# A change to a kernel

A Trainium2 kernel in raw Bass. Each change is traced through the code before it is run; then its result is given, and at the end why.

## The inputs

The reference program's inputs, by name, type and shape:

~~~text
x: float32 [2, 1024, 256]
ctx_1024: float32 [2, 77, 256]
mask_BxS2_bk0: bool [2, 77]
mask_Bx1xS2_if1: int32 [2, 1, 77]
L0_xattn_g1: float32 [256]
L0_xattn_b1: float32 [256]
L0_xattn_g2: float32 [256]
L0_xattn_b2: float32 [256]
L0_xattn_Wq: float32 [256, 1024]
L0_xattn_Wkv: float32 [256, 2048]
L0_xattn_Wout: float32 [1024, 256]
L0_ffn_gate_w: float32 [8, 256]
L0_ffn_expert_bias: float32 [8]
L0_ffn_w_up: float32 [8, 352, 256]
L0_ffn_w_down: float32 [8, 256, 352]
L0_ffn_shared_w_up: float32 [352, 256]
L0_ffn_shared_w_down: float32 [256, 352]
L1_xattn_Wq: float32 [256, 256]
L1_xattn_Wk: float32 [256, 256]
L1_xattn_Wv: float32 [256, 256]
L1_xattn_Wo: float32 [256, 256]
L1_ffn_w_gate: float32 [768, 256]
L1_ffn_w_up: float32 [768, 256]
L1_ffn_w_down: float32 [256, 768]
~~~

## The kernel

This version passes the check below. Parts that the changes do not touch are left out, as marked.

~~~python
from contextlib import ExitStack
import concourse.bass as bass
from concourse import mybir
ALU = mybir.AluOpType
ACT = mybir.ActivationFunctionType
AX = mybir.AxisListType
F32 = mybir.dt.float32
# ... lines 8 to 13 stand in the diff
P = 128
B = 2
S = 1024
C = 77
CP = C + 1
D = 256
KT = D // P
NT = B * S // P
TB = 512
NTB = B * S // TB
EPS = 1e-5
MASKED = -1e30
class Alloc:
    def __init__(self, nc, stack, tag):
        self.nc, self.stack, self.tag = nc, stack, tag
        self.sems = []
        stack.callback(self.clear)
# ... lines 31 to 34 left out
    def sb(self, name, shape, dt=F32):
        return self.stack.enter_context(self.nc.sbuf_tensor(f"{self.tag}_{name}", shape, dt))
    def ps(self, name, shape, dt=F32):
        return self.stack.enter_context(self.nc.psum_tensor(f"{self.tag}_{name}", shape, dt))
    def sem(self, name):
        self.sems.append(self.nc.alloc_semaphore(f"{self.tag}_{name}"))
        return self.sems[-1]
def f32(ap):
    return ap.bitcast(F32)
def norm_phase(nc, tag, x, ident, yt, yh, yl, prefetch, load=None, twice=None, stats=None):
    with ExitStack() as stack:
        al = Alloc(nc, stack, tag)
        y = al.sb("y", [P, NT, D])
        SLOTS = NT + B
        CONTEXT = NT
        taken = stats is not None
        stats = stats if taken else al.sb("stats", [P, SLOTS, 6])
        mv = al.sb("mv", [P, SLOTS, 2])
        rstd = al.sb("rstd", [P, SLOTS])
# ... lines 54 to 80 left out
        GT = 4
# ... lines 82 to 84 left out
        def _(sp):
            if load:
                x_dram, ident_dram = load
                for g in range(GROUPS):
                    tiles = slice(g * GT % (NT // B), g * GT % (NT // B) + GT)
# ... lines 90 to 101 left out
        if yh is not None:
            @block.gpsimd
            def _(pool):
                for bank in range(BANKS):
                    pool.wait_ge(yh_done, bank + 1)
                    cols = slice(bank * 2 * P, (bank + 1) * 2 * P)
                    nc.gpsimd.tensor_tensor(yl[:, :, cols], yt[:, :, cols], f32(yh[:, :, cols]), ALU.subtract)
        @block.vector
        def _(dve):
# ... lines 111 to 113 left out
            def moments(src, rows, slot, first, count):
                nonlocal tiles
                if not taken:
                    for t in range(count):
                        nc.vector.bn_stats(stats[0:rows, slot + t, :], src[0:rows, first + t, :]).then_inc(stats_done, 1)
# ... lines 119 to 123 left out
            def normalise(dst, src, rows, slot, first, count, done):
# ... lines 125 to 127 left out
                part = rstd[0:rows, slot:slot + count]
                nc.vector.reciprocal(part, part).then_inc(rstd_done, 1)
                dve.wait_ge(rstd_done, rounds)
                for t in range(count):
                    nc.vector.tensor_scalar(dst[0:rows, first + t, :], src[0:rows, first + t, :],
                                            mv[0:rows, slot + t, 0:1], rstd[0:rows, slot + t:slot + t + 1],
                                            ALU.subtract, ALU.mult).then_inc(done, 1)
# ... lines 135 to 155 left out
        def _(act):
            rounds = 0
            def root(rows, slot, count):
# ... lines 159 to 162 left out
                nc.scalar.activation(rstd[0:rows, slot:slot + count], mv[0:rows, slot:slot + count, 1], ACT.Sqrt,
                                     bias=eps[0:rows, 1:2] if second else eps[0:rows, 0:1],
                                     scale=1.0 + EPS if second else 1.0).then_inc(std_done, 1)
            def leave(bank):
                act.wait_ge(turned, bank + 1)
                cols = slice(bank * 2 * P, (bank + 1) * 2 * P)
                for dst in (yt, yh):
                    if dst is None:
                        continue
                    if twice:
                        for k in range(KT):
                            last = nc.scalar.activation(dst[:, k, cols], ptr[bank % 4][:, k, :], ACT.Identity,
                                                        bias=par[:, 3, k:k + 1], scale=par[:, 2, k:k + 1])
                    else:
                        last = nc.scalar.activation(dst[:, :, cols], ptr[bank % 4][:, :, :], ACT.Copy)
                    last.then_inc(yt_done if dst is yt else yh_done, 1)
# ... lines 179 to 184 left out
            for g in range(GROUPS):
# ... lines 186 to 189 left out
                if twice and g == 1:
                    act.wait_ge(cturned, 1)
                    act.wait_ge(cpad, 1)
                    for k in range(KT):
                        nc.scalar.activation(ct[:, k, :, 0:C], pct[:, k, :, 0:C], ACT.Identity,
                                             bias=par[:, 1, k:k + 1], scale=par[:, 0, k:k + 1]).then_inc(ct_done, 1)
# ... lines 196 to 219 left out
def value_phase(nc, raw, w_in, wraw, wrest, wqk_in, yh, yl, ctx_h, ctx_l, v_dram):
    with ExitStack() as stack:
        al = Alloc(nc, stack, "val")
# ... lines 223 to 260 left out
        def _(dve):
            dve.sem_inc(v_dve, 2)
# ... lines 263 to 265 left out
            nc.vector.tensor_tensor(wl[:, :, :], raw[:, :, :], f32(wh[:, :, :]), ALU.subtract).then_inc(w_split, 1)
# ... lines 267 to 280 left out
        def _(act):
            act.sem_inc(v_act, 2)
            def stationary(g, i):
                col = (g * 2 + i) * P
                cols = slice(col, col + P) if isinstance(g, int) else ds(col, P)
                nc.scalar.activation(zs[i][:, 0, :, :], f32(yh[:, :, :])[:, :, cols], ACT.Copy)
                nc.scalar.activation(zs[i][:, 1, :, :], f32(yl[:, :, :])[:, :, cols], ACT.Copy).then_inc(z_ready, 1)
            def move(g, first, last):
                for i in range(2):
# ... lines 290 to 294 left out
                    nc.scalar.activation(vs[i][:, TB:2 * TB], pv[i][1][:, :], ACT.Copy).then_inc(v_act, 1)
# ... lines 296 to 301 left out
            for b in range(B):
                act.wait_ge(mm_done, NT + b + 1 + 1)
                act.wait_ge(stored[b], NT // 2 * 16)
                nc.scalar.activation(vs[b][0:C, TB:2 * TB], pv[b][1][0:C, :], ACT.Copy).then_inc(v_act, 1)
        @block.tensor
        def _(pe):
            pe.sem_inc(mm_done, 1)
            pe.wait_ge(w_split, 2)
            def tile(i, rows, high, low):
                for n in range(2):
                    cols = slice(n * TB, (n + 1) * TB)
# ... lines 313 to 333 left out
def unit_order(j):
# ... lines 335 to 338 left out
    first = [s[0], *m[0:2], s[1], *m[2:4], s[2], *m[4:6], *k[0], s[3], *m[6:8], s[4], *m[8:10], ("sum", 0), *v[0:4]]
# ... lines 340 to 342 left out
def attention_phase(nc, wraw, wrest, par_in, wout, mask, mask_cols, yh, yl, ctx_h, ctx_l, v_dram, x, ident):
# ... lines 344 to 359 left out
    with ExitStack() as stack:
        al = Alloc(nc, stack, "att")
# ... lines 362 to 373 left out
        QUARTER = P // 4
# ... lines 375 to 445 left out
        def _(pool):
# ... lines 447 to 451 left out
            pool.sem_inc(acc_done, PSLOTS)
            with pool.Fori(0, PAIRS) as p:
                for j in range(UNITS):
                    u = p * UNITS + j
                    a = acc[j % 2]
                    for t in range(1, NKT):
# ... lines 458 to 461 left out
                        if t == 1:
                            nc.gpsimd.tensor_tensor(a[:, :, :], probs[(j * NKT) % PSLOTS][:, :, :], slot[:, :, :],
                                                    ALU.add).then_inc(acc_done, 2)
                        else:
                            pool.wait_ge(acc_done, n + PSLOTS)
                            nc.gpsimd.tensor_tensor(a[0:rows, :, :], a[0:rows, :, :], slot[0:rows, :, :],
                                                    ALU.add).then_inc(acc_done, 1)
        @block.scalar
        def _(act):
            act.sem_inc(exp_done, 2)
            act.sem_inc(o_copied, 1)
            act.wait_ge(par_in, 16 * 4)
            def weights(p):
                for dst, src in ((wh, wraw), (wl, f32(wrest[:, :, :, :]))):
                    for s in range(2):
                        last = nc.scalar.activation(dst[:, :, s, :], src[:, :, s, ds(p * P, P)], ACT.Copy,
                                                    scale=0.125 if s == 0 else 1.0)
                last.then_inc(wh_done, 1)
            def high(kind, i, n, bank, kslot):
# ... lines 481 to 483 left out
                nc.scalar.activation(dst, side[bank][:, 0:w], ACT.Copy).then_inc(high_done, 1)
# ... lines 485 to 490 left out
            with act.Fori(0, PAIRS) as p:
                for j in range(UNITS):
                    u = p * UNITS + j
                    n = first_job[j]
                    def exponentials(t):
# ... lines 496 to 504 left out
                        else:
                            nc.scalar.activation(dst, src, ACT.Exp, bias=mcol[0:C, j // 2:j // 2 + 1]).then_inc(exp_done, 1)
                    for kind, i in orders[j]:
                        if kind == "s":
                            exponentials(i)
                            if j == 1 and i == 1:
                                act.wait_ge(side_ready, p * JOBS + (PRO + last_out[0] + 1))
                                nc.scalar.activation(wop[:, :].unsqueeze(1), wo[:, ds(p, 1), :], ACT.Copy).then_inc(wop_done, 1)
# ... lines 513 to 520 left out
                    nc.scalar.activation(o_raw[:, :], po[:, :], ACT.Copy).then_inc(o_copied, 1)
        @block.vector
        def _(dve):
# ... lines 524 to 529 left out
            nc.vector.tensor_scalar(mcol[0:C, :], mcol_u[0:C, :], 1.0, -MASKED, ALU.subtract,
                                    ALU.mult).then_inc(init_dve, 1)
            dve.wait_ge(kept, 1)
            nc.vector.tensor_scalar(drop[:, :, :], keep[:, :, :], -1.0, 1.0, ALU.mult, ALU.add).then_inc(kept, 1)
            for con in (ctx_h, ctx_l):
                nc.vector.tensor_tensor(con[:, :, :, :], f32(con[:, :, :, :]),
                                        keep[:, :, :].unsqueeze(1).to_broadcast([P, KT, B, CP]),
                                        ALU.mult).then_inc(kept, 1)
            dve.wait_ge(kept, 4)
            for con, lat in ((ctx_h, yh), (ctx_l, yl)):
                for k in range(KT):
                    for b in range(B):
                        nc.vector.scalar_tensor_tensor(
                            out=con[:, k, b, :], in0=drop[:, b, :], scalar=f32(lat[:, k, b * S:b * S + 1]),
                            in1=f32(con[:, k, b, :]), op0=ALU.mult, op1=ALU.add).then_inc(ctx_done, 1)
            def job(kind, i, n, slot, highs, kslot, units):
# ... lines 546 to 577 left out
                else:
                    dve.wait_ge(high_done, highs + 1)
                    w = CP if (kind, i) == ("k", 2) else TB
                    high, low = (qh[i % 2], ql[i % 2]) if kind == "q" else (kh[kslot], kl[kslot])
                    cols = slice(0, w) if kind == "q" else slice(i * TB, i * TB + w)
# ... lines 583 to 609 left out
        def _(pe):
            pe.sem_inc(pv_done, PSLOTS)
            pe.wait_ge(wh_done, 1)
            PARTS = ((wh, yh, ctx_h), (wh, yl, ctx_l), (wl, yh, ctx_h))
            def job(kind, i, slot, unit, kslot, pslot, units):
# ... lines 615 to 642 left out
                elif kind == "sum":
                    pe.wait_ge(acc_done, units * NKT + PSLOTS)
                    for h in range(2):
                        for half in range(2):
                            part = slice((2 * h + half) * QUARTER, (2 * h + half + 1) * QUARTER)
# ... lines 648 to 756 left out
def experts_phase(nc, a, yt, yh, yl, x, ident, stats):
    with ExitStack() as stack:
        al = Alloc(nc, stack, "moe")
# ... lines 760 to 787 left out
        first = al.sb("first", [P, NT])
# ... lines 789 to 836 left out
        GT = NT // NTB
# ... lines 838 to 861 left out
        def _(pool):
            nc.gpsimd.memset(ones[:, :], 1.0)
            nc.gpsimd.memset(f32(wrow[:, :]), 0.0).then_inc(zeroed, 1)
            for bank in range(2 * NTB):
                pool.wait_ge(yh_done, bank + 1)
                cols = slice(bank * 2 * P, (bank + 1) * 2 * P)
# ... lines 868 to 874 left out
        def _(act):
            def root(g):
                act.wait_ge(var_done, g + 1)
                nc.scalar.activation(rstd[:, g * GT:(g + 1) * GT], mv[:, g * GT:(g + 1) * GT, 1], ACT.Sqrt,
                                     bias=eps[:, :]).then_inc(std_done, 1)
            def leave(g):
                for i in range(2):
                    bank = 2 * g + i
                    act.wait_ge(nturned, bank + 1)
                    cols = slice(bank * 2 * P, (bank + 1) * 2 * P)
# ... lines 885 to 935 left out
        def _(dve):
            steps = 0
            def link(instruction):
                nonlocal steps
                steps += 1
                instruction.then_inc(chain, 1)
                dve.wait_ge(chain, steps)
# ... lines 943 to 949 left out
            def normalise(g):
                dve.wait_ge(std_done, g + 1)
                part = rstd[:, g * GT:(g + 1) * GT]
# ... lines 953 to 957 left out
            def add(tile, bank):
# ... lines 959 to 1007 left out
            for i in range(NTB):
                dve.wait_ge(w_high, i + 1)
                cols = slice(i * TB, (i + 1) * TB)
                nc.vector.tensor_tensor(wrow[LOW_ROW:LOW_ROW + E, cols], wt_banks[i][0:E, :], f32(wrow[0:E, cols]),
                                        ALU.subtract).then_inc(w_low, 1)
            shared_add(3)
            dve.wait_ge(yt_done, 2 * NTB)
            def weigh(n):
# ... lines 1016 to 1019 left out
                nc.vector.tensor_tensor(routed[n % 2][:, :, :], yt[:, :, tb * TB:(tb + 1) * TB],
                                        pw[n % 2][:, :].unsqueeze(1).to_broadcast([P, KT, TB]),
                                        ALU.mult).then_inc(in_ready, 1)
            def square(n):
# ... lines 1024 to 1026 left out
                nc.vector.tensor_tensor(t[0:HR[2], 2, :], t[0:HR[2], 2, :], t[0:HR[2], 2, :],
                                        ALU.mult).then_inc(sq_done, 1)
# ... lines 1029 to 1050 left out
        def _(pe):
# ... lines 1052 to 1065 left out
            def gate(g):
# ... lines 1067 to 1072 left out
                cols = slice(g * TB, (g + 1) * TB)
# ... lines 1074 to 1196 left out
def narrow_attention_phase(nc, inputs, transfers, yt, yh, yl, x, ident, stats, ffn_weights, ffn_w_in):
    c_in, w_in, head, parity, mask_i, par_in, ctx_in = inputs
    with ExitStack() as stack:
        al = Alloc(nc, stack, "nar")
# ... lines 1201 to 1262 left out
        GT = NT // NTB
# ... lines 1264 to 1274 left out
        def _(pool):
# ... lines 1276 to 1279 left out
            for bank in range(2 * NTB):
                pool.wait_ge(yh_done, bank + 1)
                cols = slice(bank * 2 * P, (bank + 1) * 2 * P)
                nc.gpsimd.tensor_tensor(yl[:, :, cols], yt[:, :, cols], f32(yh[:, :, cols]),
                                        ALU.subtract).then_inc(yl_done, 1)
            for n in range(NT):
                p = pr[n % 2][:, 0:HC].rearrange("p (h c) -> p h c", c=C)
                pool.wait_ge(inv_done, n + 1)
                nc.gpsimd.tensor_tensor(p, p, tot[n % 2][:, :].unsqueeze(2).to_broadcast([P, H1, C]),
                                        ALU.mult).then_inc(norm_done, 1)
        @block.scalar
        def _(act):
            def leave(g):
                for bank in (2 * g, 2 * g + 1):
                    act.wait_ge(nturned, bank + 1)
                    cols = slice(bank * 2 * P, (bank + 1) * 2 * P)
                    src = turn_bank(bank).rearrange("p (k q) -> p k q", k=KT)
                    nc.scalar.activation(yt[:, :, cols], src, ACT.Copy).then_inc(yt_done, 1)
                    nc.scalar.activation(yh[:, :, cols], src, ACT.Copy).then_inc(yh_done, 1)
            def queries(i):
# ... lines 1300 to 1302 left out
                nc.scalar.activation(qt[:, m, block_of * TB:(block_of + 1) * TB], src, ACT.Copy,
                                     scale=0.25).then_inc(q_done, 1)
# ... lines 1305 to 1308 left out
            def turn(n):
# ... lines 1310 to 1312 left out
                dst, cols = prt[n // 2 % 2], slice(n % 2 * P, (n % 2 + 1) * P)
                nc.scalar.activation(dst[:, 0:8, cols], ptr[:, 0:2, :, :].rearrange("p a b q -> p (a b) q"), ACT.Copy)
                nc.scalar.activation(dst[:, 8:NC, cols], ptr[:, 2, 0:NC - 8, :], ACT.Copy).then_inc(prt_done, 1)
            def values_out(m):
# ... lines 1317 to 1319 left out
                nc.scalar.activation(ot[:, :, :], po[:, :].rearrange("p (k q) -> p k q", k=KT), ACT.Copy).then_inc(ot_done, 1)
            act.wait_ge(eps_set, 1)
            act.wait_ge(var_done, 1)
            nc.scalar.activation(rstd[:, :], mv[:, :, 1], ACT.Sqrt, bias=eps[:, :]).then_inc(std_done, 1)
            act.wait_ge(ct_turned, 1)
            nc.scalar.activation(ct[:, :, :, :], ps[:, 0, 0:KT * B * C].rearrange("p (k b c) -> p k b c", k=KT, b=B),
                                 ACT.Copy).then_inc(ct_done, 1)
            leave(0)
            for i in range(4):
                act.wait_ge(kv_ready, i + 1)
                nc.scalar.activation((kt, vt)[i // 2][:, i % 2, :, :],
                                     ps[:, i, 0:B * C].rearrange("p (b c) -> p b c", b=B), ACT.Copy).then_inc(kv_done, 1)
# ... lines 1332 to 1336 left out
            for g in range(VGROUPS):
# ... lines 1338 to 1340 left out
                nc.scalar.activation(vbd[:, 4 * g:4 * g + count, :], src, ACT.Copy).then_inc(vbd_done, 1)
# ... lines 1342 to 1354 left out
        def _(dve):
            steps = 0
            def link(instruction):
                nonlocal steps
                steps += 1
                instruction.then_inc(prep, 1)
                dve.wait_ge(prep, steps)
            def normalise(g):
                for t in range(g * GT, (g + 1) * GT):
                    nc.vector.tensor_scalar(y[:, t, :], x[:, t, :], mv[:, t, 0:1], rstd[:, t:t + 1],
                                            ALU.subtract, ALU.mult).then_inc(z_done, 1)
# ... lines 1366 to 1376 left out
            nc.vector.tensor_tensor(wq_l[:, :, :], w_in[:, 0, :, :], f32(wq_h[:, :, :]), ALU.subtract).then_inc(wq_split, 1)
# ... lines 1378 to 1397 left out
            dve.sem_inc(wq_chain, 1)
            dve.wait_ge(ffn_w_in, 16 * 3)
            dve.wait_ge(padded, 1)
            def add(m):
                dve.wait_ge(o_ready, m + 1)
                dst = x[:, 2 * m:2 * m + 2, :].rearrange("p o d -> p (o d)")
                nc.vector.tensor_tensor(dst, po[:, :], dst, ALU.add).then_inc(x_done, 1)
# ... lines 1405 to 1407 left out
            for n in range(NT):
# ... lines 1409 to 1431 left out
                nc.vector.tensor_reduce(tot[n % 2][:, :], pr[n % 2][:, 0:HC].rearrange("p (h c) -> p h c", c=C), AX.X,
                                        ALU.add).then_inc(tot_done, 1)
# ... lines 1434 to 1440 left out
        def _(pe):
# ... lines 1442 to 1545 left out
            for g in range(VGROUPS):
# ... lines 1547 to 1549 left out
                for at, (b, e) in enumerate(TURNS[4 * g:4 * g + 4]):
# ... lines 1551 to 1569 left out
FF = 768
FT = FF // P
BLOCK = 32
ACT_MAX = 2.0 ** 15 - 1.0
W_MAX = 2.0 ** 3 - 1.0
SIG_STEPS = 65536.0
ROUND = 1.5 * 2.0 ** 23
FLOOR = 1e-12
QUANT_STEPS = 7
def quantise_step(nc, dve, weights, half, step, wscale, winv, wq_chain):
    W = FT * D // 2
    NB = W // BLOCK
    n, k = step // QUANT_STEPS, step % QUANT_STEPS
    part = weights[:, n, ds(half * W, W)].rearrange("p (b i) -> p b i", i=BLOCK)
    dve.wait_ge(wq_chain, half * (3 * QUANT_STEPS) + (step + 1))
    if k == 0:
        last = nc.vector.tensor_reduce(wscale[:, :], part, AX.X, ALU.max, apply_absolute_value=True)
    elif k == 1:
        last = nc.vector.tensor_scalar(wscale[:, :], wscale[:, :], 1.0 / W_MAX, FLOOR, ALU.mult, ALU.max)
    elif k == 2:
        last = nc.vector.reciprocal(winv[:, :], wscale[:, :])
    elif k in (3, 6):
        factor = winv if k == 3 else wscale
        last = nc.vector.tensor_tensor(part, part, factor[:, :].unsqueeze(2).to_broadcast([P, NB, BLOCK]), ALU.mult)
    elif k == 4:
        last = nc.vector.tensor_scalar(part, part, ROUND, ROUND, ALU.add, ALU.subtract)
    else:
        last = nc.vector.tensor_scalar(part, part, W_MAX, None, ALU.min)
    last.then_inc(wq_chain, 1)
def quantised_ffn_phase(nc, weights, yt, xh, xl, x, ident, out):
    with ExitStack() as stack:
        al = Alloc(nc, stack, "ffn")
        gate = al.sb("gate", [P, FT, B * S])
        upv = al.sb("upv", [P, FT, B * S])
        wt_h = [al.sb(f"wt_h{i}", [P, KT, FF], F32R) for i in range(2)]
        wt_l = [al.sb(f"wt_l{i}", [P, KT, FF], F32R) for i in range(2)]
        peak = al.sb("peak", [P, 5, NTB * FT])
# ... lines 1607 to 1614 stand in the diff
        oh, ol = ([y[:, i, 0:FT * 2 * P].rearrange("p (t w) -> p t w", t=FT) for i in range(2)] for y in (xh, xl))
        pm = [al.ps(f"pm{i}", [P, TB]) for i in range(8)]
        chain = al.sem("chain")
        w_turned = al.sem("w_turned")
        w_high = al.sem("w_high")
        w_low = al.sem("w_low")
        peaks = al.sem("peaks")
        peak_all = al.sem("peak_all")
        scaled = al.sem("scaled")
# ... lines 1624 to 1647 stand in the diff
        y_done = al.sem("y_done")
        stored = al.sem("stored")
# ... lines 1650 to 1664 stand in the diff
                dst = out[b].rearrange("(h t p) d -> h p t d", p=P, h=2)
                for h in range(2):
                    n = 2 * b + h
                    sp.wait_ge(y_done, 2 * (n + 1))
                    sp.dma_start(dst[h], x[:, 4 * n:4 * n + 4, :]).then_inc(stored, 16)
            sp.wait_ge(stored, 64)
        @block.gpsimd
        def _(pool):
            def over_partitions(n):
                pool.wait_ge(peaks, n + 1)
                nc.gpsimd.partition_all_reduce(scale[:, n:n + 1], peak1[:, n:n + 1], P, RMAX).then_inc(peak_all, 1)
# ... lines 1676 to 1694 stand in the diff
        @block.scalar
        def _(act):
            act.sem_inc(up_out, FT)
            done = 0
            for n, (dst, count) in enumerate(((wt_h[0], 3), (wt_h[1], 3), (wd, 3))):
                for i in range(count):
                    done += 1
                    act.wait_ge(w_turned, done)
                    src = pm[(done - 1) % 8]
                    if n < 2:
                        for k in range(KT):
                            last = nc.scalar.activation(dst[:, k, i * 2 * P:(i + 1) * 2 * P],
                                                        src[:, k * 2 * P:(k + 1) * 2 * P], ACT.Copy)
                    else:
                        last = nc.scalar.activation(dst[:, 2 * i:2 * i + 2, :].rearrange("p t d -> p (t d)"),
                                                    src[:, :], ACT.Copy)
                    last.then_inc(w_high, 1)
            def leave(dst, base, tb, t):
                cols = slice(tb * TB, (tb + 1) * TB) if isinstance(tb, int) else ds(tb * TB, TB)
                act.wait_ge(up_ready, tb * FT + (base + t + 1))
                nc.scalar.activation(dst[:, t:t + 1, cols], pm[t][:, :].unsqueeze(1), ACT.Copy,
                                     scale=scale[:, X:X + 1]).then_inc(up_out, 1)
            act.wait_ge(scaled, X + 1)
# ... lines 1718 to 1774 stand in the diff
            def link(instruction):
                nonlocal steps
                steps += 1
                instruction.then_inc(chain, 1)
                dve.wait_ge(chain, steps)
            def make_scale(n, times=None):
                dve.wait_ge(peak_all, n + 1)
                s, r = scale[:, n:n + 1], inv[:, n:n + 1]
                if times is not None:
                    other, factor = times
                    link(nc.vector.tensor_scalar(s, s, other, factor, ALU.mult, ALU.mult))
                link(nc.vector.tensor_scalar(s, s, 1.0 / ACT_MAX, FLOOR, ALU.mult, ALU.max))
                if times is None:
                    nc.vector.reciprocal(r, s).then_inc(scaled, 1)
                else:
                    link(nc.vector.reciprocal(r, s))
                    nc.vector.tensor_scalar(r, r, other, factor, ALU.mult, ALU.mult).then_inc(scaled, 1)
# ... lines 1792 to 1799 stand in the diff
                for i in range(3):
                    dve.wait_ge(w_high, 3 * n + i + 1)
                    src = pm[(3 * n + i) % 8]
                    for k in range(KT):
                        cols = slice(i * 2 * P, (i + 1) * 2 * P)
                        last = nc.vector.tensor_tensor(wt_l[n][:, k, cols], src[:, k * 2 * P:(k + 1) * 2 * P],
                                                       f32(wt_h[n][:, k, cols]), ALU.subtract)
# ... lines 1807 to 1818 stand in the diff
                return nc.vector.tensor_reduce(peak[:, n, tb * FT:(tb + 1) * FT], tensor[:, :, tb * TB:(tb + 1) * TB],
                                               AX.X, ALU.max, apply_absolute_value=True)
            for tb in range(NTB):
                last = peaks_of_block(G, 0, tb)
# ... lines 1823 to 1854 stand in the diff
                    last = peaks_of_block(U, 1, BLOCK_LEFT.index(c))
# ... lines 1856 to 1905 stand in the diff
                                                   in1=dst, op0=ALU.mult, op1=ALU.add).then_inc(y_done, 1)
        @block.tensor
        def _(pe):
            done = 0
            for n in range(3):
                for i in range(3):
                    bank = pm[done % 8]
                    if done >= 8:
                        pe.wait_ge(w_low, 1)
                    for a in range(2):
                        for b in range(2):
                            if n < 2:
                                of_tile = weights[:, n, :].rearrange("p (t d) -> p t d", t=FT)
                                src, at = of_tile[:, 2 * i + b, a * P:(a + 1) * P], (a * 2 + b) * P
                            else:
                                flat = weights[:, 2, :].rearrange("p (t f) -> p t f", t=KT)
                                f = 2 * i + a
# ... lines 1923 to 1928 left out
            for n in range(2):
                with pe.Fori(0, NTB) as tb:
                    pe.wait_ge(x_quant, tb + 1)
                    for t in range(FT):
                        pe.wait_ge(up_out, tb * FT + (n * NTB * FT + t + 1))
                        parts = [(w, y, k) for k in range(KT)
                                 for w, y in ((wt_h[n], xh), (wt_h[n], xl), (wt_l[n], xh))]
                        for m, (w, y, k) in enumerate(parts):
# ... lines 1937 to 1939 left out
            pe.wait_ge(up_out, 2 * NTB * FT + FT)
            pe.wait_ge(wd_low, 1)
            for n in range(PARTS):
# ... lines 1943 to 1945 left out
                for a in range(2):
                    parts = [(o[n % 2], w, f) for f in range(FT) for o, w in ((oh, wd_h), (oh, wd_l), (ol, wd_h))]
                    for m, (o, w, f) in enumerate(parts):
# ... lines 1949 to 1951 left out
def cross_attention_and_experts_twice(nc, a, out):
    v_dram = nc.dram_tensor("v_scratch", (NT + B, P, INNER), F32, kind="Internal").ap()
    with ExitStack() as stack:
        al = Alloc(nc, stack, "res")
        x = al.sb("x", [P, NT, D])
        ident = al.sb("ident", [P, P])
        yh = al.sb("yh", [P, KT, B * S], F32R)
        yl = al.sb("yl", [P, KT, B * S], F32R)
        with ExitStack() as first:
            al = Alloc(nc, first, "ctx")
# ... lines 1962 to 1966 left out
            with nc.sbuf_tensor("wv_raw", [P, KT, INNER], F32) as wv_raw:
                columns = a["L0_xattn_Wkv"].rearrange("(k p) n -> p k n", p=P)
                transfers = [(wv_raw[:, :, :], columns[:, :, INNER:2 * INNER], wv_in)]
                for s, w in enumerate((a["L0_xattn_Wq"].rearrange("(k p) n -> p k n", p=P), columns)):
                    transfers += [(wraw[:, :, s, 0:INNER], w[:, :, 0:INNER], wqk_in),
                                  (wraw[:, :, s, INNER:INNER + P], w[:, :, INNER - P:INNER], wqk_in)]
                with nc.sbuf_tensor("yt0", [P, KT, B * S], F32) as yt:
                    norm_phase(nc, "n1", x, ident, yt, yh, yl, transfers, (a["x"], a["ident"]),
# ... lines 1975 to 1978 left out
        yt = stack.enter_context(nc.sbuf_tensor("yt", [P, KT, B * S], F32))
        stats = stack.enter_context(nc.sbuf_tensor("stats", [P, NT, 6], F32))
        experts_phase(nc, a, yt, yh, yl, x, ident, stats)
        al = Alloc(nc, stack, "wts")
# ... lines 1983 to 2034 left out
~~~

## The check

Each version is built for the chip and then run in the instruction-level simulator with its race detector on. The run must end, and the outputs must be finite and agree with the reference within bounds. A version can fail by a data race, a semaphore race, a deadlock, NaN or inf, wrong values, a read of memory that it has not written, or a refusal by the build. The simulator fills memory that was never written with NaN and refuses most reads of bytes that still belong to an earlier tile.

## Change 1, to the kernel above

~~~diff
--- before.py
+++ after.py
@@ -8,6 +8,8 @@
 F32R = mybir.dt.float32r
 BF16 = mybir.dt.bfloat16
 I32 = mybir.dt.int32
+I16 = mybir.dt.int16
+U16 = mybir.dt.uint16
 U8 = mybir.dt.uint8
 RMAX = bass.bass_isa.ReduceOp.max
 ds = bass.ds
@@ -1607,8 +1609,10 @@
         peak1 = al.sb("peak1", [P, 5])
         scale = al.sb("scale", [P, 5])
         inv = al.sb("inv", [P, 5])
-        magic = al.sb("magic", [P, 1])
-        unmagic = al.sb("unmagic", [P, 1])
+        CW = B * S // 2
+        CHUNKS = 2 * FT
+        SLOTS = 4
+        u_int0 = al.sb("u_int0", [P, CW], I16)
         wd = weights[:, 0, :].rearrange("p (t d) -> p t d", t=FT)
         wd_h, wd_l = (w[0][:, :, :].rearrange("p k f -> p (k f)").rearrange("p (t d) -> p t d", t=FT)
                       for w in (wt_h, wt_l))
@@ -1624,24 +1628,16 @@
         x_quant = al.sem("x_quant")
         up_ready = al.sem("up_ready")
         up_out = al.sem("up_out")
-        g_round = al.sem("g_round")
-        g_odd = al.sem("g_odd")
-        g_even = al.sem("g_even")
+        g_int_done = al.sem("g_int_done")
         sig_done = al.sem("sig_done")
-        sg_cut = al.sem("sg_cut")
-        sg_int = al.sem("sg_int")
+        sg_int_done = al.sem("sg_int_done")
         p_done = al.sem("p_done")
-        u_round = al.sem("u_round")
-        p_round = al.sem("p_round")
-        u_int = al.sem("u_int")
-        p_first = al.sem("p_first")
-        p_int = al.sem("p_int")
+        p_int_done = al.sem("p_int_done")
+        u_int_done = al.sem("u_int_done")
         o_done = al.sem("o_done")
-        o_pool = al.sem("o_pool")
-        o_round = al.sem("o_round")
         wd_high = al.sem("wd_high")
         wd_low = al.sem("wd_low")
-        o_int = al.sem("o_int")
+        o_int_done = al.sem("o_int_done")
         o_high = al.sem("o_high")
         o_low = al.sem("o_low")
         y_ready = al.sem("y_ready")
@@ -1650,15 +1646,18 @@
         block = stack.enter_context(nc.Block())
         X, G, U, GS, O = range(5)
         PARTS = NT // 2
-        CW = B * S // 2
-        CHUNKS = 2 * FT
-        SLOTS = 4
         gate_chunk = gate[:, :, :].rearrange("p t (h w) -> p (t h) w", w=CW)
         up_chunk = upv[:, :, :].rearrange("p t (h w) -> p (t h) w", w=CW)
-        sig = yt[:, :, :].rearrange("p k (h w) -> p (k h) w", w=CW)
+        up_16 = upv[:, :, :].rearrange("p t w -> p (t w)").bitcast(I16)
+        yt_16 = yt[:, :, :].rearrange("p k w -> p (k w)").bitcast(I16)
+        x_int = up_16[:, 0:KT * B * S].rearrange("p (k w) -> p k w", k=KT)
+        g_int = yt_16[:, 0:SLOTS * CW].rearrange("p (s w) -> p s w", w=CW)
+        sg_int = yt_16[:, SLOTS * CW:2 * SLOTS * CW].bitcast(U16).rearrange("p (s w) -> p s w", w=CW)
+        HALF_UP = FT * B * S
+        po_int = up_16[:, HALF_UP:2 * HALF_UP].rearrange("p (t w) -> p t w", t=FT)
         UP_KNOWN = FT
-        ON_POOL = (1, 3, 4)
-        ROUND_ORDER = (1, 0, 2, 3, 4, 5)
+        def u_int(c):
+            return u_int0[:, :] if c == 0 else up_16[:, (c - 1) * CW:c * CW]
         @block.sync
         def _(sp):
             for b in range(B):
@@ -1676,19 +1675,12 @@
             over_partitions(X)
             over_partitions(G)
             for c in range(CHUNKS):
-                if c == UP_KNOWN + 1:
+                if c == UP_KNOWN + 2:
                     over_partitions(U)
-                pool.wait_ge(sg_int, c + 1)
-                nc.gpsimd.tensor_tensor(gate_chunk[:, c, :], gate_chunk[:, c, :], sig[:, c % SLOTS, :],
+                pool.wait_ge(sg_int_done, c + 1)
+                nc.gpsimd.tensor_tensor(gate_chunk[:, c, :], g_int[:, c % SLOTS, :], sg_int[:, c % SLOTS, :],
                                         ALU.mult).then_inc(p_done, 1)
             over_partitions(GS)
-            for n, t in enumerate(ON_POOL):
-                if n == 0:
-                    pool.wait_ge(p_first, 1)
-                else:
-                    pool.wait_ge(p_int, n)
-                pool.wait_ge(u_int, 1)
-                nc.gpsimd.tensor_tensor(gate[:, t, :], gate[:, t, :], upv[:, t, :], ALU.mult).then_inc(o_pool, 1)
             pool.wait_ge(wd_high, 1)
             nc.gpsimd.tensor_tensor(wd_l, wd, f32(wd_h), ALU.subtract).then_inc(wd_low, 1)
             over_partitions(O)
@@ -1718,57 +1710,41 @@
             with act.Fori(0, NTB) as tb:
                 for t in range(FT):
                     leave(gate, 0, tb, t)
-            def rounded(c):
+            def integers(c):
                 act.wait_ge(scaled, G + 1)
-                nc.scalar.activation(gate_chunk[:, c, :], gate_chunk[:, c, :], ACT.Identity, bias=magic[:, :],
-                                     scale=inv[:, G:G + 1]).then_inc(g_round, 1)
-            def round_up(first, last):
-                act.wait_ge(scaled, U + 1)
-                for c in range(first, last):
-                    nc.scalar.activation(up_chunk[:, c, :], up_chunk[:, c, :], ACT.Identity, bias=magic[:, :],
-                                         scale=inv[:, U:U + 1]).then_inc(u_round, 1)
+                if c >= SLOTS:
+                    act.wait_ge(p_done, c - SLOTS + 1)
+                nc.scalar.activation(g_int[:, c % SLOTS, :], gate_chunk[:, c, :], ACT.Copy,
+                                     scale=inv[:, G:G + 1]).then_inc(g_int_done, 1)
             for c in range(CHUNKS):
                 if c < UP_KNOWN:
                     for n in range(4 * c, 4 * c + 4):
                         leave(upv, NTB * FT, n // FT, n % FT)
                 if c == 0:
-                    rounded(0)
+                    integers(0)
                 if c + 1 < CHUNKS:
-                    rounded(c + 1)
-                if c % 2:
-                    act.wait_ge(g_round, c + 1)
-                    nc.scalar.activation(gate_chunk[:, c, :], gate_chunk[:, c, :], ACT.Identity,
-                                         bias=unmagic[:, :]).then_inc(g_odd, 1)
-                act.wait_ge(g_odd if c % 2 else g_even, c // 2 + 1)
-                if c >= SLOTS:
-                    act.wait_ge(p_done, c - SLOTS + 1)
-                nc.scalar.activation(sig[:, c % SLOTS, :], gate_chunk[:, c, :], ACT.Sigmoid,
+                    integers(c + 1)
+                act.wait_ge(g_int_done, c + 1)
+                nc.scalar.activation(gate_chunk[:, c, :], g_int[:, c % SLOTS, :], ACT.Sigmoid,
                                      scale=scale[:, G:G + 1]).then_inc(sig_done, 1)
-                ahead = 2 * (c - UP_KNOWN - 2)
-                if ahead >= 0:
-                    round_up(ahead, ahead + 2)
-            round_up(ahead + 2, CHUNKS)
+            nc.scalar.activation(wd_h, wd, ACT.Copy).then_inc(wd_high, 1)
             act.wait_ge(scaled, GS + 1)
-            for n, t in enumerate(ROUND_ORDER):
-                nc.scalar.activation(gate[:, t, :], gate[:, t, :], ACT.Identity, bias=magic[:, :],
-                                     scale=inv[:, GS:GS + 1]).then_inc(p_round, 1)
-                if t in ON_POOL[1:]:
-                    act.wait_ge(p_round, n + 1)
-                    nc.scalar.activation(gate[:, t, :], gate[:, t, :], ACT.Identity,
-                                         bias=unmagic[:, :]).then_inc(p_int, 1)
-            nc.scalar.activation(wd_h, wd, ACT.Copy).then_inc(wd_high, 1)
+            act.wait_ge(u_int_done, 1)
+            for t in range(FT):
+                nc.scalar.activation(po_int[:, t, :], gate[:, t, :], ACT.Copy,
+                                     scale=inv[:, GS:GS + 1]).then_inc(p_int_done, 1)
             act.wait_ge(scaled, O + 1)
             for n in range(PARTS + 1):
                 if n < PARTS:
                     cols = slice(n * 2 * P, (n + 1) * 2 * P)
-                    nc.scalar.activation(gate[:, :, cols], gate[:, :, cols], ACT.Identity, bias=magic[:, :],
-                                         scale=inv[:, O:O + 1]).then_inc(o_round, 1)
+                    nc.scalar.activation(po_int[:, :, cols], gate[:, :, cols], ACT.Copy,
+                                         scale=inv[:, O:O + 1]).then_inc(o_int_done, 1)
                 if n >= 1:
                     m = n - 1
-                    act.wait_ge(o_int, m + 1)
+                    act.wait_ge(o_int_done, m + 1)
                     if m >= 2:
                         act.wait_ge(y_ready, m - 1)
-                    nc.scalar.activation(oh[m % 2], gate[:, :, m * 2 * P:(m + 1) * 2 * P], ACT.Copy).then_inc(o_high, 1)
+                    nc.scalar.activation(oh[m % 2], po_int[:, :, m * 2 * P:(m + 1) * 2 * P], ACT.Copy).then_inc(o_high, 1)
         @block.vector
         def _(dve):
             steps = 0
@@ -1792,8 +1768,6 @@
                 dve.wait_ge(scaled, n + 1)
             def reduce_peak(n, parts):
                 nc.vector.tensor_reduce(peak1[:, n:n + 1], peak[:, n, 0:parts], AX.X, ALU.max).then_inc(peaks, 1)
-            nc.vector.memset(magic[:, :], ROUND)
-            nc.vector.memset(unmagic[:, :], -ROUND)
             link(nc.vector.tensor_reduce(peak[:, X, 0:KT], yt[:, :, :], AX.X, ALU.max, apply_absolute_value=True))
             nc.vector.tensor_reduce(peak1[:, X:X + 1], peak[:, X, 0:KT], AX.X, ALU.max).then_inc(peaks, 1)
             for n in range(2):
@@ -1807,12 +1781,11 @@
                     last.then_inc(w_low, 1)
             make_scale(X)
             for tb in range(NTB):
-                part = yt[:, :, tb * TB:(tb + 1) * TB]
-                high = xh[:, :, tb * TB:(tb + 1) * TB]
-                link(nc.vector.tensor_scalar(part, part, inv[:, X:X + 1], ROUND, ALU.mult, ALU.add))
-                link(nc.vector.tensor_scalar(part, part, ROUND, None, ALU.subtract))
-                link(nc.vector.tensor_copy(high, part))
-                nc.vector.tensor_tensor(xl[:, :, tb * TB:(tb + 1) * TB], part, f32(high), ALU.subtract).then_inc(x_quant, 1)
+                cols = slice(tb * TB, (tb + 1) * TB)
+                link(nc.vector.tensor_scalar(x_int[:, :, cols], yt[:, :, cols], inv[:, X:X + 1], None, ALU.mult))
+                link(nc.vector.tensor_copy(xh[:, :, cols], x_int[:, :, cols]))
+                nc.vector.tensor_tensor(xl[:, :, cols], x_int[:, :, cols], f32(xh[:, :, cols]),
+                                        ALU.subtract).then_inc(x_quant, 1)
             def peaks_of_block(n, product, tb):
                 dve.wait_ge(up_out, FT + (product * NTB + tb + 1) * FT)
                 tensor = (gate, upv)[product]
@@ -1823,32 +1796,20 @@
             link(last)
             reduce_peak(G, NTB * FT)
             make_scale(G)
-            def up_integers(group):
-                dve.wait_ge(u_round, 3 * group + 3)
-                part = up_chunk[:, 3 * group:3 * group + 3, :]
-                return nc.vector.tensor_scalar(part, part, ROUND, None, ALU.subtract)
-            def integers(c):
-                dve.wait_ge(g_round, c + 1)
-                nc.vector.tensor_scalar(gate_chunk[:, c, :], gate_chunk[:, c, :], ROUND, None,
-                                        ALU.subtract).then_inc(g_even, 1)
             def peak_of_chunk(c):
                 dve.wait_ge(p_done, c + 1)
                 return nc.vector.tensor_reduce(peak[:, GS, c:c + 1], gate_chunk[:, c, :], AX.X, ALU.max,
                                                apply_absolute_value=True)
-            integers(0)
+            def integers_of_up(c):
+                return nc.vector.tensor_scalar(u_int(c), up_chunk[:, c, :], inv[:, U:U + 1], None, ALU.mult)
             LAG = 2
             BLOCK_LEFT = (1, 3, 4, UP_KNOWN)
             for c in range(CHUNKS):
-                if c % 2:
-                    if c + 1 < CHUNKS:
-                        integers(c + 1)
-                if c >= CHUNKS - 2:
-                    up_integers(c - (CHUNKS - 2))
                 dve.wait_ge(sig_done, c + 1)
-                sg = sig[:, c % SLOTS, :]
-                nc.vector.tensor_scalar(sg, sg, SIG_STEPS, SIG_STEPS - 1.0, ALU.mult, ALU.min).then_inc(sg_cut, 1)
-                dve.wait_ge(sg_cut, c + 1)
-                nc.vector.tensor_scalar(sg, sg, ROUND, ROUND, ALU.add, ALU.subtract).then_inc(sg_int, 1)
+                if c >= SLOTS:
+                    dve.wait_ge(p_done, c - SLOTS + 1)
+                nc.vector.tensor_scalar(sg_int[:, c % SLOTS, :], gate_chunk[:, c, :], SIG_STEPS, None,
+                                        ALU.mult).then_inc(sg_int_done, 1)
                 if c >= LAG:
                     peak_of_chunk(c - LAG)
                 if c in BLOCK_LEFT:
@@ -1856,50 +1817,37 @@
                 if c == UP_KNOWN:
                     link(last)
                     reduce_peak(U, NTB * FT)
-                if c == UP_KNOWN + 1:
+                if c == UP_KNOWN + 2:
                     make_scale(U)
+                if c >= UP_KNOWN + 2:
+                    for i in range(3 * (c - UP_KNOWN - 2), 3 * (c - UP_KNOWN - 2) + 3):
+                        link(integers_of_up(i))
             for c in range(CHUNKS - LAG, CHUNKS):
                 last = peak_of_chunk(c)
             link(last)
             reduce_peak(GS, CHUNKS)
-            up_integers(2)
+            assert 3 * (CHUNKS - UP_KNOWN - 2) == CHUNKS
+            dve.sem_inc(u_int_done, 1)
             make_scale(GS, (scale[:, G:G + 1], 1.0 / SIG_STEPS))
-            up_integers(3).then_inc(u_int, 1)
-            dve.wait_ge(u_int, 1)
-            dve.wait_ge(p_round, 1)
-            nc.vector.tensor_scalar(gate[:, ON_POOL[0], :], gate[:, ON_POOL[0], :], ROUND, None,
-                                    ALU.subtract).then_inc(p_first, 1)
-            def peak_of_tile(t):
-                link(nc.vector.tensor_reduce(peak[:, O, t:t + 1], gate[:, t, :], AX.X, ALU.max, apply_absolute_value=True))
-            PEAKS_OF_POOL = ((), (0,), (1, 2))
-            on_dve = 0
             for t in range(FT):
-                if t in ON_POOL:
-                    continue
-                dve.wait_ge(p_round, ROUND_ORDER.index(t) + 1)
-                nc.vector.scalar_tensor_tensor(out=gate[:, t, :], in0=gate[:, t, :], scalar=ROUND, in1=upv[:, t, :],
-                                               op0=ALU.subtract, op1=ALU.mult).then_inc(o_done, 1)
-                on_dve += 1
-                dve.wait_ge(o_done, on_dve)
-                peak_of_tile(t)
-                for n in PEAKS_OF_POOL[on_dve - 1]:
-                    dve.wait_ge(o_pool, n + 1)
-                    peak_of_tile(ON_POOL[n])
+                dve.wait_ge(p_int_done, t + 1)
+                for h in range(2):
+                    last = nc.vector.tensor_tensor(gate_chunk[:, 2 * t + h, :], po_int[:, t, h * CW:(h + 1) * CW],
+                                                   u_int(2 * t + h), ALU.mult)
+                last.then_inc(o_done, 1)
+                dve.wait_ge(o_done, t + 1)
+                last = nc.vector.tensor_reduce(peak[:, O, t:t + 1], gate[:, t, :], AX.X, ALU.max, apply_absolute_value=True)
+            link(last)
             link(nc.vector.tensor_scalar(peak1[:, X:X + 1], scale[:, GS:GS + 1], scale[:, U:U + 1], None, ALU.mult))
             reduce_peak(O, FT)
             make_scale(O, (peak1[:, X:X + 1], 1.0))
-            for n in range(PARTS + 3):
+            for n in range(PARTS + 2):
                 if n < PARTS:
-                    cols = slice(n * 2 * P, (n + 1) * 2 * P)
-                    dve.wait_ge(o_round, n + 1)
-                    nc.vector.tensor_scalar(gate[:, :, cols], gate[:, :, cols], ROUND, None, ALU.subtract).then_inc(o_int, 1)
-                if 1 <= n <= PARTS:
-                    m = n - 1
-                    dve.wait_ge(o_high, m + 1)
-                    nc.vector.tensor_tensor(ol[m % 2], gate[:, :, m * 2 * P:(m + 1) * 2 * P], f32(oh[m % 2]),
+                    dve.wait_ge(o_high, n + 1)
+                    nc.vector.tensor_tensor(ol[n % 2], po_int[:, :, n * 2 * P:(n + 1) * 2 * P], f32(oh[n % 2]),
                                             ALU.subtract).then_inc(o_low, 1)
-                if n >= 3:
-                    m = n - 3
+                if n >= 2:
+                    m = n - 2
                     dve.wait_ge(y_ready, m + 1)
                     dst = x[:, 2 * m:2 * m + 2, :].rearrange("p t d -> p (t d)")
                     nc.vector.scalar_tensor_tensor(out=dst, in0=pm[m % 4][:, :], scalar=scale[:, O:O + 1],
~~~

### Trace

1. The diff, in order.
 - Names I16 and U16 are added.
 - `magic`, `unmagic` go; `u_int0` [P, 1024] int16 comes; `CW`, `CHUNKS`, `SLOTS` move up.
 - Semaphores for rounding go; `g_int_done`, `sg_int_done`, `p_int_done`, `u_int_done`, `o_int_done` come.
 - Int16 and uint16 views: `x_int`, `po_int`, `u_int(c)` for c >= 1 on `upv`; `g_int`, `sg_int` (uint16) on `yt`.
 - Pool: product reads `g_int`, `sg_int`; its `ON_POOL` products go; `over_partitions(U)` moves to c == 8.
 - ACT: `integers(c)`, Sigmoid into `gate_chunk`, `wd_h` earlier, `po_int` written twice, `oh` read from it.
 - DVE: `x_int`, `sg_int`, `u_int`, the products, peaks, and a tail of PARTS + 2 trips.

2. Space. Visible buffers per partition: gate and upv 98304 B, wt_h and wt_l 24576, x, yh, yl, yt 65536, weights 3·1536·4 = 18432, stats 384, ident 512, peak 480, three [P, 5] tiles 60. That is 208284; `u_int0` adds 2048, giving 210332. The Trainium skill's SBUF page gives about 208 KiB usable, so about 2,500 B remain. The weight allocations after `al = Alloc(nc, stack, "wts")` are left out, so a remainder there cannot be added. The printed sum fits.

3. View bounds. `upv` holds 6·2048·4 = 49152 B, 24576 int16. `x_int` takes int16 0:4096, the bytes of tile 0. `u_int(11)` ends at int16 11264, byte 22528. `po_int` starts at int16 12288, byte 24576, and ends at 24576 int16. So `u_int` and `po_int` are disjoint. `yt` holds 8192 int16: `g_int` 0:4096, `sg_int` 4096:8192. Nothing runs out.

4. Does `x_int` collide with the up product stored in `upv`? DVE writes it with `link`, copies to `xh` with `link`, and the subtraction increments `x_quant` on completion. PE waits `pe.wait_ge(x_quant, tb + 1)` in the gate product. ACT's first `leave(upv, NTB * FT, ...)` waits `up_ready` of 25, after every gate matmul, hence after all four `x_quant`. All KT rows of each column range are written before being read. That order holds.

5. Does `g_int` overwrite `yt` too soon? `act.wait_ge(scaled, G + 1)` needs make_scale(G), issued by DVE after the four linked `yt` reads. The DVE writes of `sg_int` come later still. The view is free by then.

6. Chunk loop, c = 0: ACT writes `g_int` slot 0 and 1, waits `g_int_done` 1, then Sigmoid overwrites `gate_chunk` 0, whose old value was read by that finished copy. DVE waits `sig_done` 1 and writes `sg_int` slot 0. Pool waits `sg_int_done` 1, reads both slots and writes `gate_chunk` 0, which DVE has finished reading. DVE's peak waits `p_done`.

7. Slot reuse, c = 4: `integers(4)` runs in trip 3 and waits `p_done` 1, so Pool has left slot 0; Sigmoid 0 finished before that product could start. DVE's `sg_int` at c = 4 waits the same `p_done` 1. Trip 11 waits `p_done` 8. Is a cycle possible? `integers(c + 1)` needs product c − 3, whose Sigmoid precedes it on ACT; DVE at c needs product c − 2 for the peak, whose `sg_int` is already issued. No cycle.

8. U peak. `leave` runs four times per trip: 8 by c = 1, 16 by c = 3, 20 by c = 4, 24 by c = 5. `BLOCK_LEFT` needs 6, 12, 18, 24, so it is met. `reduce_peak(U)` is at DVE c = 6. Pool at c = 8 waits `peaks` 3, after products 0 to 7. DVE at c = 8 first needs `p_done` 7 for `peak_of_chunk(6)`, then `peak_all` 3. Pool needs only `sg_int_done` up to 8 before that reduction. Both advance, and `scaled` rises in the order X, G, U, GS, O.

9. `u_int` written over `upv` while chunks remain unread? Chunk i lies at bytes [4096i, 4096i + 4096); `u_int(i)` at [2048(i−1), 2048i). i = 0 goes to `u_int0`. i = 1 writes [0, 2048), chunk 0, already read and waited by `link`. i = 3 writes [4096, 6144) of chunk 1. i = 11 writes [20480, 22528) of chunk 5. No instruction overlaps its own input, so the vector page's warning on partly overlapping operands does not apply. Trips 8 to 11 convert 12 chunks. The peak reads of `upv` precede, the last of them linked at c = 6.

10. `dve.sem_inc(u_int_done, 1)` is a sequencer increment, and the PSUM page warns that such an increment does not signal completion. Here every conversion is followed by `dve.wait_ge(chain, steps)` inside `link`, so all twelve have finished. ACT's `po_int` write then cannot hit an unread chunk.

11. First `po_int`: ACT waits `scaled` 4, which follows all twelve `p_done` through DVE, so its `gate` reads are ordered. DVE waits `p_int_done` t + 1 before overwriting `gate` tile t; `gate_chunk` 2t + h covers the h half, matching `po_int[:, t, h * CW:...]`. `o_done` rides on the second half; DVE is strict FIFO, as the skill's overview of TensorE queues says of DVE. The reduction waits it, and `link(last)` closes the peaks before `reduce_peak(O, FT)`.

12. `wd_h` earlier: it overwrites wt_h[0], read by the gate product only. ACT has consumed every gate and up bank through `up_ready`, so those matmuls ended. Pool's `wd_l` still waits `wd_high`. Its source `wd` was written by ACT long before, and ACT has since waited on its own later `g_int_done`. No loss here.

13. Second `po_int` after `scaled` 5: the products' reads ended before the O peak. n = 0 writes columns 0:256; n = 1 waits `o_int_done` 1 and copies to `oh[0]`. DVE waits `o_high` 1, writes `ol[0]`. At m = 2 ACT waits `y_ready` 1, PE done with slot 0; DVE's `ol[0]` follows `o_high` 3. The tail handles m = 0 to 7 in ten trips. DVE at n = 2 waits `o_high` 3, which needs PE part 0, whose `o_low` was issued at n = 0. PE's lines 1943 to 1945 are left out; outputs are now consumed one trip earlier, which cannot delay it.

14. Operands. ACT, DVE and Pool all access SBUF here in 2-byte types, element aligned. Mixed int16, uint16 and fp32 inputs are converted to fp32 by the vector page; Pool's ordinary elementwise path also computes in fp32. `inv` as a [P, 1] scale is a form used by `leave`.

15. Values. Formerly rounding was explicit and the sigmoid was capped at 65535. Now `SIG_STEPS, None, ALU.mult` goes into uint16, and a sigmoid near 1 gives 65536. The Trainium skill does not say whether the conversion rounds to nearest or saturates. Overflow needs a gate value above about 11.8; truncation would shift values by under one step of 32767 or 65536. Peaks scaled to 32767 stay in int16. A residual risk of wrong values remains open.

16. Weighing. No race, hang or unwritten read appears. Open risks are conversion at the top of uint16 and the tight space. The riskiest access, `u_int(i)` written into the buffer still being read, is closed by `link(integers_of_up(i))` together with `dve.sem_inc(u_int_done, 1)` before ACT's wait. The forecast is a pass.

Verdict before the run: it passes the check (chance of passing: 80 in 100).

### Result

The version was refused by the build.

~~~text
AssertionError: tensor_tensor on nc.gpsimd: mult with in0 dt.int16, in1 dt.uint16 and out dt.float32 has no Pool-engine datapath: with a floating-point out the Pool engine runs only pow, or add, subtract and mult on floating-point inputs (neuron-cc: NCC_IBIR766 "the Pool engine only supports pow/add/subtract/mult for float TensorTensor", or NCC_IXCG966 / NCC_IXCG083 when in0 is a 32- or 64-bit integer); use nc.vector.tensor_tensor
  line 1980, in kernel: cross_attention_and_experts_twice(nc, args, out)
  line 1941, in cross_attention_and_experts_twice: quantised_ffn_phase(nc, weights, yt, yh, yl, x, ident, out)
  line 1670, in quantised_ffn_phase: @block.gpsimd
  line 1681, in _: nc.gpsimd.tensor_tensor(gate_chunk[:, c, :], g_int[:, c % SLOTS, :], sg_int[:, c % SLOTS, :],
~~~

## Trying a fix

The build refuses Pool's product in the chunk loop: `nc.gpsimd.tensor_tensor(gate_chunk[:, c, :], g_int[...], sg_int[...], ALU.mult)`. The change made `g_int` int16 and `sg_int` uint16, while `gate_chunk` stays float32. The message says that with a floating-point output the Pool engine multiplies only floating-point inputs, so step 14's reading of the Pool path was wrong. Before the change both inputs were float32.

The other printed Pool subtractions take float32 views, and the later products of `po_int` and `u_int` already run on DVE. One repair is to put this product on an engine that takes both integer types, and to keep `p_done`. Float copies for Pool would need room and undo the integer buffers. DVE already writes `sg_int` and reads the product, so it needs only a wait on `sg_int_done`.

~~~diff
--- before.py
+++ after.py
@@ -1675,10 +1675,5 @@
             over_partitions(X)
             over_partitions(G)
-            for c in range(CHUNKS):
-                if c == UP_KNOWN + 2:
-                    over_partitions(U)
-                pool.wait_ge(sg_int_done, c + 1)
-                nc.gpsimd.tensor_tensor(gate_chunk[:, c, :], g_int[:, c % SLOTS, :], sg_int[:, c % SLOTS, :],
-                                        ALU.mult).then_inc(p_done, 1)
+            over_partitions(U)
             over_partitions(GS)
             pool.wait_ge(wd_high, 1)
@@ -1811,4 +1806,7 @@
                 nc.vector.tensor_scalar(sg_int[:, c % SLOTS, :], gate_chunk[:, c, :], SIG_STEPS, None,
                                         ALU.mult).then_inc(sg_int_done, 1)
+                dve.wait_ge(sg_int_done, c + 1)
+                nc.vector.tensor_tensor(gate_chunk[:, c, :], g_int[:, c % SLOTS, :], sg_int[:, c % SLOTS, :],
+                                        ALU.mult).then_inc(p_done, 1)
                 if c >= LAG:
                     peak_of_chunk(c - LAG)
~~~

No printed Pool product reads integers any more. `sig_done` orders `g_int` before the DVE product, and `sg_int_done` orders both the factor and the last read of `gate_chunk`. `p_done` still reaches 12 and frees slots for ACT; Pool's U and GS reductions wait only on `peaks`, so no cycle arises. No space is added. A sigmoid near 1 becoming 65536 in uint16, or a refusal further down that the first one hid, remains the risk. Chance of passing: 81 in 100.

The patched version passed the check.

The run confirms that the integer product builds on DVE and that the chunk loop passes with `p_done` incremented there; the patched version was not run on a chip. The patch cures the fault for the check. It gives up the Pool product and keeps the integer buffers. The run does not show whether any sigmoid reached 65536. No further change was needed to pass the check.

## Why change 1 failed

The deciding rule comes from the build's assertion: what an engine may compute depends on the operation together with the input and output types, and Pool's multiplication into a floating-point output does not take two integer inputs.

Before the change the instruction multiplied `gate_chunk` by `sig`, both float32 views, and wrote float32, so it fell inside the allowed set.

On a chip. The build refuses this version, so no program exists and nothing reaches a chip.

The trace in hindsight. Step 14 let the Pool operands pass on this ground, which does not support that conclusion: "Mixed int16, uint16 and fp32 inputs are converted to fp32 by the vector page; Pool's ordinary elementwise path also computes in fp32." Legality was assumed from arithmetic precision. The precision in which an engine computes does not establish which input types it accepts. The printed declarations (`bitcast(I16)`, `bitcast(U16)`, `gate` by the F32 default) already showed that this was the one Pool instruction whose input types changed from float to integer.

Step 6 traced that product for order alone. Step 16 ranked uint16 conversion and space as the open risks and never named the Pool operand types. Step 12's "read by the gate product only" is too narrow: DVE's subtraction into `wt_l[n]` also reads `wt_h[0]`, though long before `wd_h` overwrites it, so its conclusion stands.

On step 15's open risk, the patched version still has the uncapped `SIG_STEPS` conversion into uint16, and it passed the check. That does not settle how a value of 65536 would be converted.

To carry over. When a change turns float operands of a Pool `tensor_tensor` into integers and keeps a floating-point output, check that exact combination of operation and types for Pool; integer conversion described for the vector engine does not establish it.
